# A change to a kernel

A Trainium2 kernel in raw Bass. Each change is traced through the code before it is run; then its result is given, and at the end why.

## The inputs

The reference program's inputs, by name, type and shape:

~~~text
x: float32 [8, 100, 256]
ctx_512: float32 [8, 361, 128]
L0_attn_Wk: float32 [256, 256]
L0_attn_bk: float32 [256]
L0_attn_Wv: float32 [256, 1024]
L0_attn_bv: float32 [1024]
L0_attn_Wf: float32 [1024, 256]
L0_attn_bf: float32 [256]
L0_xattn_Wq: float32 [256, 256]
L0_xattn_bq: float32 [256]
L0_xattn_Wk: float32 [128, 256]
L0_xattn_bk: float32 [256]
L0_xattn_Wv: float32 [128, 256]
L0_xattn_bv: float32 [256]
L0_ffn_W_shared: float32 [256, 256]
L0_ffn_b_shared: float32 [256]
L0_ffn_W_experts: float32 [8, 256, 256]
L0_ffn_b_experts: float32 [8, 256]
L0_ffn_W_router: float32 [8, 256]
L0_ffn_b_router: float32 [8]
L1_attn_w_qkv: float32 [768, 256]
L1_attn_w_proj: float32 [256, 256]
L1_attn_b_proj: float32 [256]
L1_xattn_Wq: float32 [256, 256]
L1_xattn_bq: float32 [256]
L1_xattn_Wk: float32 [128, 256]
L1_xattn_bk: float32 [256]
L1_xattn_Wv: float32 [128, 256]
L1_xattn_bv: float32 [256]
L1_xattn_Wo: float32 [256, 256]
L1_xattn_bo: float32 [256]
L1_ffn_centroids: float32 [8, 256]
L1_ffn_routing_bias: float32 [8]
L1_ffn_Wfc_r: float32 [8, 1024, 256]
L1_ffn_Wproj_r: float32 [8, 256, 1024]
L1_ffn_Wfc_sh: float32 [2, 1024, 256]
L1_ffn_Wproj_sh: float32 [2, 256, 1024]
L2_attn_w_qkv: float32 [256, 768]
L2_attn_b_qkv: float32 [768]
L2_attn_w_proj: float32 [256, 256]
L2_attn_b_proj: float32 [256]
L2_xattn_Wq: float32 [256, 1024]
L2_xattn_Wk: float32 [128, 1024]
L2_xattn_Wv: float32 [128, 1024]
L2_xattn_Wo: float32 [1024, 256]
L2_xattn_bo: float32 [256]
L2_ffn_w1_w: float32 [1024, 256]
L2_ffn_w1_s: float32 [1024]
L2_ffn_w2_w: float32 [1024, 256]
L2_ffn_w2_s: float32 [1024]
L2_ffn_h1_w: float32 [1024, 1024]
L2_ffn_h1_s: float32 [1024]
L2_ffn_h2_w: float32 [1024, 1024]
L2_ffn_h2_s: float32 [1024]
L2_ffn_w3_w: float32 [256, 1024]
L2_ffn_w3_s: float32 [256]
L3_attn_Wq: float32 [256, 256]
L3_attn_Wk: float32 [256, 64]
L3_attn_Wv: float32 [256, 64]
L3_attn_Wo: float32 [256, 256]
L3_xattn_Wq: float32 [256, 256]
L3_xattn_Wkv: float32 [512, 128]
L3_xattn_Wo: float32 [256, 256]
L3_ffn_gru_w_ih: float32 [3072, 256]
L3_ffn_gru_w_hh: float32 [3072, 1024]
L3_ffn_expr_w: float32 [1024, 256]
L3_ffn_ctx_w: float32 [1024, 256]
L3_ffn_ctx_b: float32 [1024]
L3_ffn_gate_w: float32 [8, 512, 256]
L3_ffn_up_w: float32 [8, 512, 256]
L3_ffn_down_w: float32 [8, 256, 512]
L3_ffn_shared_gate_w: float32 [512, 256]
L3_ffn_shared_up_w: float32 [512, 256]
L3_ffn_shared_down_w: float32 [256, 512]
~~~

## The kernel

This version passes the check below. Parts that the changes do not touch are left out, as marked.

~~~python
from contextlib import ExitStack, contextmanager
import numpy as np
import concourse.bass as bass
from concourse import mybir
F32 = mybir.dt.float32
I32 = mybir.dt.int32
ACT = mybir.ActivationFunctionType
ALU = mybir.AluOpType
AX = mybir.AxisListType.X
B, S, D, E = 8, 100, 256, 8
T = B * S
P = 128
C = D // P
# ... lines 14 to 18 left out
F1, E1 = 1024, 10
F2 = 1024
F3, E3 = 512, 9
G, ED = 1024, 128
HALF = T // 2
TILES = -(-T // P)
EPS = 1e-5
MASKED = -1e30
# ... lines 27 to 34 left out
WA, WA_N = packing(
# ... lines 36 to 45 left out
WC, WC_N = packing(
    ("wq", C * 512), ("wqs", C * 512), ("wk", C * 512), ("wks", C * 512), ("wv", C * 512), ("wo", 4 * D),
    ("x_wq", C * 512), ("x_wk", 512), ("x_wv", 512), ("x_wo", 4 * D))
AT_WA = 0
# ... lines 50 to 55 stand in the diff
ARENA = 43400
assert WB_N + WC_N <= AT_WORK and AT_W12 + 4096 <= ARENA
KINDS = dict(A=("first", "whole", "mixture", "turned", "cross"), B=("causal", "wide"), C=("band", "cross"))
ROUNDS = dict(causal=1, wide=8, first=1, whole=1, mixture=0, turned=1, cross=4, band=1)
TILES_OF = dict(causal=2, wide=8, first=2, whole=1, mixture=0, turned=1, cross=8, band=2)
MASKED_TILES = dict(causal=2, wide=0, first=2, whole=0, mixture=0, turned=0, cross=0, band=2)
SCALED = dict(causal=0, wide=8, first=0, whole=0, mixture=0, turned=1, cross=0, band=0)
PEAKS = dict(causal=0, wide=8, first=0, whole=1, mixture=0, turned=1, cross=0, band=0)
# ... lines 64 to 73 stand in the diff
        self.before, self.now = dict(d_evac=2, a_evac=2), {}
        self.lap, self.per, self.parity = None, {}, {"d": 0, "a": 0}
    def add(self, key, n=1):
        self.now[key] = self.now.get(key, 0) + n
        return self.now[key]
    def got(self, key):
        return self.now.get(key, 0)
    def value(self, key, n):
        value = self.before.get(key, 0) + n
        assert value > 0, (key, value)
        if self.lap is not None and self.per.get(key, 0):
            return self.lap * self.per[key] + value
        return value
    def wait(self, key, n):
        self.eng.wait_ge(self.sems[key], self.value(key, n))
    def next(self, key, n=1):
        self.wait(key, self.add(key, n))
    @contextmanager
    def laps(self, laps, per):
        for key, n in self.now.items():
            self.before[key] = self.before.get(key, 0) + n
        self.now, self.per = {}, per
        with self.eng.Fori(0, laps) as lap:
            self.lap = lap
            yield lap
        wrong = {key: n for key, n in self.now.items() if per.get(key) != n}
        assert not wrong, (wrong, self.now)
        for key, n in per.items():
            self.before[key] = self.before.get(key, 0) + laps * n
        self.now, self.lap, self.per = {}, None, {}
def build(nc, dram, out):
    with ExitStack() as ctx:
        def sb(name, shape):
            return ctx.enter_context(nc.sbuf_tensor(name, shape, F32))
        def scratch(name, shape):
            return nc.dram_tensor(name, shape, F32, kind="Internal").ap()
        X = sb("X", [S, B * D])
        XN = sb("XN", [S, B * D])
        XNT = sb("XNT", [P, C, T])
        const = sb("const_sb", [P, CONST_N])
        arena = sb("arena", [P, ARENA])
        stats = sb("stats", [S, B, 8])
        rstd = sb("rstd", [S, 2 * B])
        gates = sb("gates", [S, E1, B])
        gate_now = sb("gate_now", [S, B])
        idle = sb("idle", [S, 96])
        idle_g = sb("idle_g", [S, 1])
        small = sb("small", [S, 16, B, E])
# ... lines 122 to 125 left out
        peaks2 = sb("peaks2", [S, 3, 4, 2])
        rbias = sb("rbias", [S, E])
        banks = ctx.enter_context(nc.psum_tensor("banks", [P, 8, 512], F32))
# ... lines 129 to 134 stand in the diff
            if len(dims) == 1:
                a = a.rearrange("p (k n) -> p k n", k=dims[0])
            return a
        def cst(name):
            at, n = CONST[name]
            return const[:, at:at + n]
        ident, ones, ones8 = cst("ident"), cst("ones"), cst("ones8")[0:1, :]
        h0T = arena[:, AT_WORK:AT_WORK + 6400].rearrange("p (f t) -> p f t", f=8)
        h1T = arena[:, AT_WORK + 6400:AT_WORK + 12800].rearrange("p (f t) -> p f t", f=8)
        fc = arena[:, AT_FW:AT_FW + 2048].rearrange("p (k f) -> p k f", k=2)
        pj = arena[:, AT_FW + 2048:AT_FW + 4096].rearrange("p (f d) -> p f d", f=8)
# ... lines 146 to 149 left out
        w3s = arena[:, 6144:6400]
        s2 = arena[:, 6400:6432].rearrange("p (m f) -> p m f", m=4)
        y2 = arena[:, 6656:6656 + 2 * D].rearrange("p (i d) -> p i d", i=2)
# ... lines 153 to 158 stand in the diff
            nonlocal g0
            a = arena[:, g0:g0 + n]
            g0 += n
# ... lines 162 to 181 left out
        prod = arena[0:S, 5120:5120 + G]
# ... lines 183 to 263 left out
        names = (
            "d_full", "d_evac", "a_full", "a_evac",
            "xn", "root_in", "root_out", "gate_d", "gate_e", "turn0", "turn1", "v_step", "a_step", "silu", "phase", "raw",
            "gates0", "gates1", "pre", "rz_done", "n_in", "n_done", "h_new", "h_turned", "xw0", "xw1", "l_x0", "l_x1", "l_whh",
# ... lines 268 to 274 stand in the diff
        block = ctx.enter_context(nc.Block())
        RING = {"d": 4, "a": 6}
        MARK = {}
# ... lines 278 to 280 left out
        def before(table, ph, i, own=0):
# ... lines 282 to 315 left out
        def _(pe):
            n = Count(pe, sem)
            def open_unit(ring):
                n.wait(ring + "_evac", n.got(ring + "_evac") - 1)
                bank = RING[ring] + n.parity[ring]
                n.parity[ring] ^= 1
                return banks[:, bank, :], n.add(ring + "_evac")
            def evacuated(ring, unit=None):
# ... lines 324 to 329 stand in the diff
                    last = nc.tensor.transpose(u[:, c * S:(c + 1) * S], src[:, c * P:(c + 1) * P], ident[0:S, 0:S])
                full(ring, last)
                return k
            def tokens(ring, parts, cols, bias=None):
# ... lines 334 to 341 left out
            def wait(name, value):
                if passed.get(name, 0) < value:
                    pe.wait_ge(sem[name], value)
                    passed[name] = value
            opened, ring, held = [0, 0], [1], []
            def open_m(*key):
# ... lines 348 to 350 left out
                if opened[e]:
                    wait("m_evac%d" % e, opened[e])
# ... lines 353 to 355 left out
            def need(*key):
                _, _, evac, value = unit_of(key)
                wait(evac, value)
            def turn_group(ph, s, g):
                wait("ln", norms_before(ph, s, g) + 1)
# ... lines 361 to 651 left out
            def wide_step(ph, i, r, e):
# ... lines 653 to 685 left out
                if 0 <= p - 1 < 8 * B:
# ... lines 687 to 693 left out
                    for c, (lo, hi) in enumerate(EXACT):
                        for jj in range(2):
                            head = 2 * u + jj
                            last = nc.tensor.matmul(wide_out[0][64 * jj:64 * jj + 64, columns_of(u % 4)],
                                                    vW[0:hi - lo, j % 2, c, 64 * head:64 * head + 64],
                                                    pTw[0:hi - lo, (p - 1) % 2, jj, columns_of(c)], start=c == 0, stop=c == KC - 1,
                                                    skip_group_check=True)
# ... lines 701 to 704 left out
            def stream(ph):
                for i in range(-3, items_of(ph) + 2):
                    if i == (-1 if ph == "C" else -3):
                        wait("set_done", 1 + "ABC".index(ph))
                    now, then = kind_of(ph, i), kind_of(ph, i + 1)
                    past, later = kind_of(ph, i - 1), kind_of(ph, i + 2)
# ... lines 711 to 757 left out
                wait("t_free", before(TILES_OF, ph, items_of(ph)))
                wait("sc_free", before(ROUNDS, ph, items_of(ph)))
                for e in range(2):
                    wait("m_evac%d" % e, opened[e])
            pe.wait_ge(sem["l_const"], 16)
            pe.wait_ge(sem["psum_set"], 1)
            u, full_ = open_m("A", "causalT")
            nc.tensor.transpose(u[0:S, 0:S], cst("causal")[0:S, :], ident[0:S, 0:S]).then_inc(sem[full_], 1)
# ... lines 766 to 773 left out
            def all_features(ring, parts, half):
                u, k = open_unit(ring)
                for i, (w, x) in enumerate(parts):
                    last = nc.tensor.matmul(u[:, 0:HALF], w, x[:, half * HALF:(half + 1) * HALF],
                                            start=i == 0, stop=i == len(parts) - 1)
                full(ring, last)
                return k
            def down(hid, w, chunks):
                for b in range(B):
                    tokens("d", [(hid[:, f, b * S:(b + 1) * S], w[:, f, :]) for f in range(chunks)], D)
            def router_rows(w):
                u, _ = open_unit("d")
                for b in range(B):
                    for kk in range(C):
                        last = nc.tensor.matmul(u[0:S, b * E:(b + 1) * E], XNT[:, kk, b * S:(b + 1) * S], w[:, kk, :],
                                                start=kk == 0, stop=kk == C - 1)
                full("d", last)
# ... lines 791 to 805 stand in the diff
            pe.wait_ge(sem["l_w2"], 48)
            for f in range(8):
                for half in range(2):
                    all_features("a", [(w1[:, kk, f * P:(f + 1) * P], XNT[:, kk, :]) for kk in range(C)], half)
# ... lines 810 to 823 left out
            pe.wait_ge(sem["l_wc"], 16)
# ... lines 825 to 828 left out
            def input_gates(i):
                rows = min(P, T - i * P)
                for q in range(6):
                    ring = "ad"[q % 2]
# ... lines 833 to 854 left out
            def gates(i, c, blocks, opens=False):
# ... lines 856 to 890 left out
        def _(act):
            n = Count(act, sem)
            def take():
                n.next("a_full")
                bank = RING["a"] + n.parity["a"]
                n.parity["a"] ^= 1
                n.add("a_evac")
                return banks[:, bank, :]
            def evac(dst, rows, cols, func=ACT.Copy, scale=1.0):
                nc.scalar.activation(dst, like(dst, take()[0:rows, 0:cols]), func, scale=scale).then_inc(sem["a_evac"], 1)
            def taken(*key):
                u, full_, evac_, value = unit_of(key)
# ... lines 903 to 1018 left out
            def stream(ph):
                nc.scalar.preload_act_table(ACT.Exp)
                for i in range(-3, items_of(ph) + 2):
                    if i == (-1 if ph == "C" else -3):
                        act.wait_ge(sem["set_done"], 1 + "ABC".index(ph))
                    now, then = kind_of(ph, i), kind_of(ph, i + 1)
                    past, later = kind_of(ph, i - 1), kind_of(ph, i + 2)
                    if ph == "A" and i == 0:
                        act.wait_ge(sem["l_wa"], 32)
# ... lines 1028 to 1072 left out
            stream("A")
            def turned_all():
                for b in range(B):
                    evac(XNT[:, :, b * S:(b + 1) * S], P, 2 * S)
# ... lines 1077 to 1090 stand in the diff
            for f in range(8):
                for half in range(2):
                    if 2 * f + half >= 2:
                        n.wait("d_evac", 2 * f + half - 1)
                    u = take()
                    nc.scalar.activation(silu2[:, half, :], u[:, 0:HALF], ACT.Silu, scale=s2[:, 0, f:f + 1]
                                         ).then_inc(sem["a_evac"], 1)
            for i in range(16):
                dst = h1T if i < 8 else h0T
                for half in range(2):
                    u = take()
                    nc.scalar.activation(dst[:, i % 8, half * HALF:(half + 1) * HALF], u[:, 0:HALF], ACT.Gelu,
                                         scale=s2[:, 2 + i // 8, i % 8:i % 8 + 1]).then_inc(sem["a_evac"], 1)
# ... lines 1104 to 1132 left out
            n.wait("gate_d", n.add("gate_d"))
            nc.scalar.activation(small[:, 12, :, 0], small[:, 11, :, 0], ACT.Exp).then_inc(sem["gate_e"], 1)
            n.add("gate_e")
            n.add("d_evac")
            with n.laps(E3, LAP_F3):
                for i in range(8):
                    n.wait("d_evac", i - 1)
                    u = take()
                    nc.scalar.activation(silu3[:, i % 2, :], u[:, 0:HALF], ACT.Silu).then_inc(sem["a_evac"], 1)
        @block.vector
        def _(dve):
            n = Count(dve, sem)
            steps = [0]
            def step(ins):
                steps[0] += 1
                ins.then_inc(sem["v_step"], 1)
                dve.wait_ge(sem["v_step"], steps[0])
# ... lines 1150 to 1152 left out
            def signal(key, by=1):
                signals[0] += 1
                nc.vector.memset(idle[:, signals[0]:signals[0] + 1], 0.0).then_inc(sem[key], by)
            @contextmanager
            def laps(count, per):
                dve.sem_clear(sem["v_step"])
                steps[0] = 0
                with n.laps(count, per) as lap:
                    yield lap
                    settle()
                    dve.sem_clear(sem["v_step"])
                    steps[0] = 0
            def take():
                n.next("d_full")
                bank = RING["d"] + n.parity["d"]
                n.parity["d"] ^= 1
                n.add("d_evac")
                return banks[:, bank, :]
            def emptied(last):
                last.then_inc(sem["d_evac"], 1)
            def own():
                n.wait("d_evac", n.got("d_evac"))
            def kernel_rows(u, chunks, width=S):
                return u[:, 0:chunks * width].rearrange("p (k s) -> p k s", k=chunks)
            def evac(dst, rows, cols):
                emptied(nc.vector.tensor_copy(dst, like(dst, take()[0:rows, 0:cols])))
            def inverse_root(y, x, t):
# ... lines 1180 to 1182 left out
                for _ in range(3):
                    if x.shape[1] == 1:
                        step(nc.vector.scalar_tensor_tensor(t, y, x, y, ALU.mult, ALU.mult))
                    else:
                        step(nc.vector.tensor_tensor(t, y, y, ALU.mult))
# ... lines 1188 to 1194 stand in the diff
                rank = cst("rank")[0:S, :].unsqueeze(1).to_broadcast([S, nb, E])
                hot = (8, 9)
                for r in range(2):
                    step(nc.vector.tensor_reduce(col(2), score, AX, ALU.max))
                    step(nc.vector.tensor_tensor(t(3), score, wide_(col(2)), ALU.is_equal))
                    step(nc.vector.tensor_tensor(t(4), t(3), rank, ALU.mult))
                    step(nc.vector.tensor_reduce(col(5), t(4), AX, ALU.max))
                    step(nc.vector.tensor_tensor(t(hot[r]), t(4), wide_(col(5)), ALU.is_equal))
                    step(nc.vector.tensor_tensor(t(6), t(hot[r]), value, ALU.mult))
# ... lines 1204 to 1215 stand in the diff
            def taken(*key):
                u, full_, evac_, value = unit_of(key)
                dve.wait_ge(sem[full_], value)
                return u, evac_
            def emptied_now(last, *key):
                _, _, evac_, value = unit_of(key)
                last.then_inc(sem[evac_], 1)
                dve.wait_ge(sem[evac_], value)
# ... lines 1224 to 1233 left out
            def rotated(dst, key, scale, shift):
                rotations[0] += 1
                turn_c, turn_s = turn[:, rotations[0] % 2, 0:4 * S], turn[:, rotations[0] % 2, 4 * S:]
                for part, (name, t) in enumerate((("cos", turn_c), ("sin", turn_s))):
                    u, _ = taken(*key, part)
# ... lines 1239 to 1242 left out
            def group_work(ph, i, r):
                for s, kind in enumerate(KINDS[ph]):
                    for g in range(2):
# ... lines 1246 to 1250 left out
                        if kind == "mixture" and (at_, r) == (0, 3):
                            u, _ = taken(ph, s, g, "router")
# ... lines 1253 to 1303 left out
            def divided(ph, i):
                kind, oT = kind_of(ph, i), mem[ph]["oT"]
                if kind == "whole":
                    u, _ = taken(ph, "pv", i)
                    xs = X[:, (i % B) * D:(i % B + 1) * D]
# ... lines 1309 to 1315 left out
            def add_out(ph, i):
                u, _ = taken(ph, "out", i)
                xs = X[:, (i % B) * D:(i % B + 1) * D]
# ... lines 1319 to 1331 left out
            def expert_pair(ph, i, j):
                b = i % B
                xs = X[:, b * D:(b + 1) * D]
                u, _ = taken(ph, "expert", i, j)
# ... lines 1336 to 1376 left out
            def stream(ph):
                for i in range(-3, items_of(ph) + 2):
                    if i == (-1 if ph == "C" else -3):
                        dve.wait_ge(sem["set_done"], 1 + "ABC".index(ph))
                    now, then, past = kind_of(ph, i), kind_of(ph, i + 1), kind_of(ph, i - 1)
# ... lines 1382 to 1422 left out
            nc.vector.memset(stats[:, :, :], 0.0).then_inc(sem["d_evac"], 2)
            nc.vector.memset(small[:, :, :, :], 0.0).then_inc(sem["a_evac"], 2)
            nc.vector.memset(banks[:, 6:8, 4 * S:416], 0.0).then_inc(sem["psum_set"], 1)
            settle()
            dve.wait_ge(sem["l_x"], 16)
# ... lines 1428 to 1430 left out
            dve.wait_ge(sem["l_const"], 16)
# ... lines 1432 to 1434 left out
            def norm_all():
# ... lines 1436 to 1444 left out
                                                   rstd[:, b:b + 1], ALU.subtract, ALU.mult)
                last.then_inc(sem["xn"], 1)
                n.next("xn")
# ... lines 1448 to 1475 stand in the diff
            dve.wait_ge(sem["l_wb"], 16 * 4)
            stream("B")
            phase_over()
            norm_all()
            dve.wait_ge(sem["l_w2"], 48)
# ... lines 1481 to 1487 left out
            for b in range(B):
                xs = X[:, b * D:(b + 1) * D]
# ... lines 1490 to 1498 left out
            n.wait("a_evac", n.got("a_evac"))
# ... lines 1500 to 1549 left out
            for b in range(B):
# ... lines 1551 to 1559 left out
                n.wait("a_evac", n.add("a_evac", 2))
                step(nc.vector.tensor_tensor(prod, ex, ex, ALU.mult))
                step(nc.vector.tensor_reduce(dots[:, 1, b, :], eight(prod), AX, ALU.add))
                nc.vector.tensor_tensor(prod, ex, rb, ALU.mult).then_inc(sem["R_used"], 1)
# ... lines 1564 to 1587 left out
            nc.vector.tensor_reduce(t7, g3, AX, ALU.add).then_inc(sem["root_in"], 1)
# ... lines 1589 to 1594 left out
            nc.vector.tensor_reduce(pen[:, 8:9], gsq.rearrange("p b q -> p (b q)"), AX, ALU.add).then_inc(sem["pen_in"], 1)
            emptied(nc.vector.tensor_scalar(pen[:, 9:10], take()[0:S, 0:1], 1.0 / T, 1.0, ALU.mult, ALU.add))
            own()
# ... lines 1598 to 1603 stand in the diff
                for f in range(4):
                    for half in range(2):
                        n.next("a_evac")
                        emptied(nc.vector.tensor_tensor(h3[:, f, half * HALF:(half + 1) * HALF], take()[:, 0:HALF],
# ... lines 1608 to 1612 left out
        def _(pool):
            steps = [0]
            def step(ins):
                steps[0] += 1
                ins.then_inc(sem["g_step"], 1)
                pool.wait_ge(sem["g_step"], steps[0])
# ... lines 1619 to 1638 left out
            pool.wait_ge(sem["l_const"], 16)
# ... lines 1640 to 1644 left out
            nc.gpsimd.memset(idle_g[:, :], 0.0).then_inc(sem["set_done"], 1)
            for g in range(2):
                norm_group("A", 0, g)
                pool.wait_ge(sem["ln"], g + 1)
                for b in range(4 * g, 4 * g + 4):
                    xs = X[:, b * D:(b + 1) * D]
                    last = nc.gpsimd.tensor_tensor(xs, xs, XN[:, b * D:(b + 1) * D], ALU.add)
                last.then_inc(sem["doubled"], 1)
            pool.wait_ge(sem["l_wa"], 32)
            step(nc.gpsimd.tensor_scalar(yq, wa("y_bq"), 0.25, None, ALU.mult))
            step(nc.gpsimd.tensor_scalar(yk, wa("y_bk"), kone[:, :], None, ALU.add))
            nc.gpsimd.memset(idle_g[:, :], 0.0).then_inc(sem["y_set"], 1)
            for s in range(1, len(KINDS["A"])):
# ... lines 1658 to 1663 stand in the diff
            pool.wait_ge(sem["l_wb"], 16 * 4)
# ... lines 1665 to 1670 stand in the diff
            for g in range(2):
                norm_group("C", 0, g)
            pool.wait_ge(sem["set_open"], 1)
            presets("C")
            step(nc.gpsimd.memset(vS.rearrange("p b (j e) -> p (b j) e", j=4)[:, :, HD:], 1.0))
            nc.gpsimd.memset(idle_g[:, :], 0.0).then_inc(sem["set_done"], 1)
# ... lines 1677 to 1679 left out
        def _(sp):
            def load(dst, name, s, n=16):
                sp.dma_start(dst, dram[name]).then_inc(sem[s], n)
            load(const[:, :], "const", "l_const")
            sp.dma_start(X[:, :].rearrange("s (b d) -> s b d", b=B), dram["x"].rearrange("b s d -> s b d")).then_inc(sem["l_x"], 16)
            n = Count(sp, sem)
            first_end = WA["x_wq"][0]
            sp.dma_start(arena[:, 0:first_end], dram["WA"][:, 0:first_end]).then_inc(sem["l_wa0"], 16)
            def row_of(name):
                at_, n_ = WA[name]
                return dram["WA"][0:1, at_:at_ + n_]
            f_at, f_n = WA["f_b"]
            for b in range(4):
                sp.dma_start(f_b4[32 * b:32 * b + 9, :], dram["WA"][0:9, f_at:f_at + f_n]).then_inc(sem["l_small"], 16)
# ... lines 1694 to 1702 left out
            sp.dma_start(arena[:, first_end:WA_USED], dram["WA"][:, first_end:WA_USED]).then_inc(sem["l_wa"], 16)
            sp.wait_ge(sem["l_wa"], 16)
            wo_at = WA["y_wo"][0]
            sp.dma_start(arena[16:17, wo_at:wo_at + D], row_of("r_y_bo")).then_inc(sem["l_wa"], 16)
            sp.dma_start(cent[:, :], dram["centroids"]).then_inc(sem["l_rb"], 16)
            sp.dma_start(rbias[:, :], dram["routing_bias"].partition_broadcast(S)).then_inc(sem["l_rb"], 16)
            turned_rows = turned.rearrange("b (c p s) -> b p c s", c=C, p=P)
            turned_back = turned.rearrange("b (s d) -> b s d", s=S)
            for b in range(B):
                _, _, evac_, value = unit_of(("A", "pv", 3 * B + b))
                sp.wait_ge(sem[evac_], value)
                sp.dma_start(turned_rows[b], XNT[:, :, columns_of(b)]).then_inc(sem["o_turn"], 16)
                sp.wait_ge(sem["o_turn"], 16 * b + 16)
                if b >= 2:
# ... lines 1717 to 1723 stand in the diff
                         bias_of("r_bv").rearrange("o (h e) -> (o h) e", h=H)[:, 0:HD].partition_broadcast(P)).then_inc(sem["l_wb"], 16)
            sp.dma_start(xbo_row, bias_of("r_x_bo")).then_inc(sem["l_wb"], 16)
# ... lines 1726 to 1738 stand in the diff
            sp.wait_ge(sem["phase"], 3)
            load(arena[:, 6400:6432], "s2", "l_w2")
            load(arena[:, 4096:6144], "w3", "l_w3")
            sp.dma_start(w3s[0:S, :], dram["w3s"].partition_broadcast(S)).then_inc(sem["l_w3"], 16)
            def load_last_pair():
                load(arena[:, AT_WC:AT_WC + WC_N], "WC", "l_wc")
                sp.dma_start(mem["C"]["ctx"], ctx_rows).then_inc(sem["l_ctxs"], 16)
                sp.wait_ge(sem["l_wc"], 16)
# ... lines 1747 to 1752 left out
                at_wo, _ = WC["wo"]
# ... lines 1754 to 1757 left out
            for i in range(16):
                if i >= 4:
                    sp.wait_ge(sem["a_evac"], MARK["slots"][i - 4])
# ... lines 1761 to 1774 left out
            for i in range(TILES):
                rows = min(P, T - i * P)
                sp.wait_ge(sem["a_evac"], MARK["xw"]["a_evac"] + 3 * i + 3)
                sp.wait_ge(sem["d_evac"], MARK["xw"]["d_evac"] + 3 * i + 3 + (i > 0))
# ... lines 1779 to 1783 left out
            for i in range(2):
                for j in range(4):
                    sp.dma_start(xin[32 * j:32 * j + B, i], x_rows[i, j]).then_inc(sem["l_x%d" % i], 16)
# ... lines 1787 to 1811 left out
                sp.wait_ge(sem["a_evac"], e * LAP_F3["a_evac"] + MARK["F3"]["a_evac"])
                sp.wait_ge(sem["d_evac"], e * LAP_F3["d_evac"] + MARK["F3"]["d_evac"] - 8)
                sp.dma_start(arena[:, AT_FW:AT_FW + 2048], gus[bass.ds(e, 1)].rearrange("o p n -> (o p) n")).then_inc(sem["l_gu"], 16)
                sp.wait_ge(sem["d_evac"], e * LAP_F3["d_evac"] + MARK["F3"]["d_evac"])
# ... lines 1816 to 1837 left out
def constants():
# ... lines 1839 to 1848 left out
    return dict(
        ident=np.eye(P, dtype=np.float32), rank=np.tile(E - np.arange(E, dtype=np.float32), (P, 1)),
        causal=np.where(i[None] <= i[:, None], 0, MASKED).astype(np.float32),
# ... lines 1852 to 1854 left out
def layouts(a):
# ... lines 1856 to 1898 left out
    return dict(
        const=pack(CONST, CONST_N, constants()), x=a["x"], ctxT=context.reshape(B * CTX, NKP),
        WA=pack(WA, WA_N, wa), WB=pack(WB, WB_N, wb), WC=pack(WC, WC_N, wc),
        centroids=rows_first(a["L1_ffn_centroids"].T), routing_bias=a["L1_ffn_routing_bias"],
        fc=stack(list(a["L1_ffn_Wfc_r"]) + list(a["L1_ffn_Wfc_sh"])),
        pj=stack(list(a["L1_ffn_Wproj_r"]) + list(a["L1_ffn_Wproj_sh"])),
# ... lines 1905 to 1910 left out
def kernel(**inputs):
# ... lines 1912 to 1915 left out
    dram = {name: nc.dram_tensor(name, m.shape, F32, kind="ExternalInput").ap() for name, m in arrays.items()}
# ... lines 1917 to 1919 left out
~~~

## The check

Each version is built for the chip and then run in the instruction-level simulator with its race detector on. The run must end, and the outputs must be finite and agree with the reference within bounds. A version can fail by a data race, a semaphore race, a deadlock, NaN or inf, wrong values, a read of memory that it has not written, or a refusal by the build. The simulator fills memory that was never written with NaN and refuses most reads of bytes that still belong to an earlier tile.

## Change 1, to the kernel above

~~~diff
--- before.py
+++ after.py
@@ -50,6 +50,9 @@
 AT_WB = 0
 AT_WC = WB_N
 AT_WORK = 21500
+AT_PAIRS = 15300
+AT_FW2 = 27900
+AT_PJ3 = 31996
 AT_FW = 34300
 AT_WORK2 = 38396
 AT_W12 = 39304
@@ -64,10 +67,9 @@
 WA_USED = WA["r_a_bv"][0]
 WB_USED = WB["r_bv"][0]
 SMALL_LOADS = 10
-LAP_F1 = dict(d_evac=8, a_evac=16)
+PAIR_TILES = (T * 2 + E * (P - 1)) // P
 LAP_F3 = dict(d_evac=16, a_evac=8)
-for per in (LAP_F1, LAP_F3):
-    per.update(d_full=per["d_evac"], a_full=per["a_evac"])
+LAP_F3.update(d_full=LAP_F3["d_evac"], a_full=LAP_F3["a_evac"])
 class Count:
     def __init__(self, eng, sems):
         self.eng, self.sems = eng, sems
@@ -129,6 +131,8 @@
         turned = scratch("turned", (B, D * S))
         history = scratch("history", (B, S, G))
         xw = scratch("xw", (T, 3 * G))
+        pair_rows = scratch("pair_rows", (PAIR_TILES * P, D))
+        pair_outs = scratch("pair_outs", (PAIR_TILES * P, D))
         def cut(pack, base, name, *dims):
             at, n = pack[name]
             a = arena[:, base + at:base + at + n]
@@ -153,6 +157,36 @@
         silu2 = arena[:, AT_WORK2:AT_WORK2 + 800].rearrange("p (r t) -> p r t", r=2)
         gu3 = arena[:, AT_FW:AT_FW + 2048].rearrange("p (u k f) -> p u k f", u=2, k=2)
         dn3 = arena[:, AT_FW + 2048:AT_FW + 3072].rearrange("p (f d) -> p f d", f=4)
+        def block_of(at_, *dims):
+            n_ = int(np.prod(dims))
+            names_ = "abc"[:len(dims)]
+            a = arena[:, at_:at_ + n_]
+            return a if len(dims) == 1 else a.rearrange("p (%s) -> p %s" % (" ".join(names_), " ".join(names_)), **dict(zip(names_[:-1], dims)))
+        up_at = (AT_W12, AT_FW, AT_FW2)
+        down_at = (AT_W12 + 2048, AT_FW + 2048, AT_PJ3)
+        up_w = [block_of(a_, 2, 1024) for a_ in up_at]
+        down_w = [block_of(a_, 8, D) for a_ in down_at]
+        held_down = block_of(AT_FW2 + 2048, 8, D)
+        pair_x = block_of(AT_PAIRS, 3, D)
+        pair_xT = block_of(AT_PAIRS + 768, 2, C, P)
+        pair_h = block_of(AT_PAIRS + 1280, 2, 8, P)
+        pair_y = block_of(AT_PAIRS + 3328, 2, D)
+        at_sort = AT_PAIRS + 3840
+        earlier = arena[0:S, at_sort:at_sort + S]
+        below = arena[0:S, at_sort + 100:at_sort + 164].rearrange("p (e k) -> p e k", e=E)
+        steps_of = arena[0:S, at_sort + 164:at_sort + 172]
+        tile_no = arena[0:1, at_sort + 172:at_sort + 196]
+        chosen = arena[0:S, at_sort + 196:at_sort + 260].rearrange("p (b e) -> p b e", b=B)
+        place = arena[0:S, at_sort + 260:at_sort + 324].rearrange("p (b e) -> p b e", b=B)
+        work8 = arena[0:S, at_sort + 324:at_sort + 388].rearrange("p (b e) -> p b e", b=E)
+        count8 = arena[0:S, at_sort + 388:at_sort + 428].rearrange("p (k e) -> p k e", e=E)
+        rows_f = arena[0:S, at_sort + 428:at_sort + 444].rearrange("p (k b) -> p k b", k=2)
+        rows_i = arena[0:S, at_sort + 444:at_sort + 460].bitcast(I32)
+        tiles_c = arena[0:1, at_sort + 460:at_sort + 652].rearrange("p (t e) -> p t e", e=E)
+        tiles_f = arena[0:1, at_sort + 652:at_sort + 676]
+        tiles_i = arena[0:1, at_sort + 676:at_sort + 700].bitcast(I32)
+        pair_back = arena[0:S, AT_W12:AT_W12 + 16 * D].rearrange("p (b k d) -> p b k d", b=B, k=2)
+        assert at_sort + 700 <= AT_WORK
         whh = arena[:, 0:24576].rearrange("p (u j g n) -> p u j g n", u=8, j=4, g=3)
         g0 = 30720
         def gru(n):
@@ -268,7 +302,10 @@
             "pen_in", "R_used", "zeroed",
             "m_full0", "m_full1", "m_evac0", "m_evac1", "sc_full", "sc_free", "t_full", "t_masked", "t_free", "t_free_d", "ln", "known", "rotated", "set_open", "set_done", "y_set", "psum_set", "g_step", "peaks", "scaled", "divided", "gelu", "gates_ready", "doubled",
             "l_ctxs", "l_wo", "l_wa0", "l_small",
-            "l_const", "l_x", "l_wa", "l_wb", "l_wc", "l_fc", "l_pj", "l_rb", "l_w2", "l_s0", "l_s1",
+            "picked", "placed", "tiles_known", "zero_set", "xt_full", "xt_evac", "y_ready",
+            "l_zero", "l_sorted", "l_up0", "l_up1", "l_up2", "l_down0", "l_down1", "l_down2", "l_held", "l_shared",
+            "l_px0", "l_px1", "l_px2", "l_py0", "l_py1", "l_back0", "l_back1", "l_back2", "l_back3",
+            "l_const", "l_x", "l_wa", "l_wb", "l_wc", "l_rb", "l_w2", "l_s0", "l_s1",
             "l_s2", "l_s3", "l_w3", "l_gru", "l_cw", "l_h0", "l_h1", "l_gu", "l_dn", "l_ew", "l_R0", "l_R1",
             "o_turn", "l_out")
         sem = {name: ctx.enter_context(nc.semaphore(name)) for name in names}
@@ -324,6 +361,7 @@
                 n.wait(ring + "_evac", n.got(ring + "_evac") if unit is None else unit)
             def full(ring, last):
                 last.then_inc(sem[ring + "_full"], 1)
+                n.add(ring + "_full")
             def turn_rows(ring, src, chunks):
                 u, k = open_unit(ring)
                 for c in range(chunks):
@@ -791,15 +829,74 @@
             turn_all()
             pe.wait_ge(sem["l_rb"], 32)
             router_rows(cent[:, :].rearrange("p (k e) -> p k e", k=C))
-            MARK["F1"] = {key: n.value(key, n.got(key)) for key in ("d_evac", "a_evac")}
-            with n.laps(E1, LAP_F1) as e:
-                pe.wait_ge(sem["l_fc"], 16 * e + 16)
+            def features(w, units):
+                for i in units:
+                    k = all_features("a", [(w[:, kk, i // 2 * P:i // 2 * P + P], XNT[:, kk, :]) for kk in range(C)], i % 2)
+                return n.value("a_full", k)
+            def sort_pairs(k):
+                pe.wait_ge(sem["picked"], k)
+                u, _ = open_unit("d")
+                nc.tensor.matmul(u[0:S, 0:B * E], earlier, chosen.rearrange("p b e -> p (b e)"), start=True, stop=False, skip_group_check=True)
+                for b in range(B - 1):
+                    later = u[0:S, (b + 1) * E:B * E].rearrange("p (b e) -> p b e", e=E)
+                    nc.tensor.matmul(later, ones[0:S, 0:S], chosen[:, b, :].unsqueeze(1).to_broadcast([S, B - 1 - b, E]),
+                                     start=False, stop=b == B - 2, skip_group_check=True)
+                for b in range(B):
+                    last = nc.tensor.matmul(u[0:S, B * E:B * E + E], ones[0:S, 0:S], chosen[:, b, :], start=b == 0, stop=b == B - 1,
+                                            skip_group_check=True)
+                full("d", last)
+            def turn_pairs(t):
+                pe.wait_ge(sem["l_px%d" % (t % 3)], 16 * (t // 3 + 1))
+                if t >= 2:
+                    pe.wait_ge(sem["xt_evac"], t - 1)
+                for kk in range(C):
+                    last = nc.tensor.transpose(banks[:, t % 2, kk * P:kk * P + P], pair_x[:, t % 3, kk * P:kk * P + P], ident)
+                last.then_inc(sem["xt_full"], 1)
+            def pairs_up(t):
+                pe.wait_ge(sem["xt_evac"], t + 1)
+                pe.wait_ge(sem["l_up%d" % (t % 3)], 16 * (t // 3 + 1))
+                for half in range(2):
+                    u, k = open_unit("a")
+                    for q in range(4):
+                        f = 4 * half + q
+                        for kk in range(C):
+                            last = nc.tensor.matmul(u[:, q * P:q * P + P], up_w[t % 3][:, kk, f * P:f * P + P], pair_xT[:, t % 2, kk, :],
+                                                    start=kk == 0, stop=kk == C - 1, skip_group_check=True)
+                    full("a", last)
+                MARK["up"].append(n.value("a_full", k))
+                return k
+            def pairs_down(t, k):
+                evacuated("a", k)
+                pe.wait_ge(sem["l_down%d" % (t % 3)], 16 * (t // 3 + 1))
+                u, k = open_unit("d")
                 for f in range(8):
-                    for half in range(2):
-                        all_features("a", [(fc[:, kk, f * P:(f + 1) * P], XNT[:, kk, :]) for kk in range(C)], half)
-                evacuated("a")
-                pe.wait_ge(sem["l_pj"], 16 * e + 16)
-                down(h0T, pj, 8)
+                    last = nc.tensor.matmul(u[:, 0:D], pair_h[:, t % 2, f, :], down_w[t % 3][:, f, :], start=f == 0, stop=f == 7)
+                full("d", last)
+                MARK["down"].append(n.value("d_full", k))
+            MARK["up"], MARK["down"] = [], []
+            pe.wait_ge(sem["l_shared"], 16)
+            features(up_w[1], range(8))
+            sort_pairs(1)
+            MARK["shared1_up"] = features(up_w[1], range(8, 16))
+            evacuated("a")
+            pe.wait_ge(sem["l_shared"], 32)
+            down(h0T, down_w[1], 8)
+            MARK["shared1_down"] = n.value("d_full", n.got("d_evac"))
+            pe.wait_ge(sem["l_held"], 16)
+            MARK["shared2_up"] = features(up_w[2], range(16))
+            turn_pairs(0)
+            ups = []
+            RING["a"] = 2
+            for t in range(PAIR_TILES + 1):
+                if t + 1 < PAIR_TILES:
+                    turn_pairs(t + 1)
+                if t < PAIR_TILES:
+                    ups.append(pairs_up(t))
+                if t >= 1:
+                    pairs_down(t - 1, ups[t - 1])
+            RING["a"] = 6
+            pe.wait_ge(sem["l_held"], 32)
+            down(h0T, held_down, 8)
             pe.wait_ge(sem["l_wb"], 16 * 4)
             stream("B")
             turn_all()
@@ -1077,14 +1174,20 @@
             turned_all()
             act.wait_ge(sem["raw"], 1)
             nc.scalar.activation(small[:, 0:2], small[:, 14:16], ACT.Sigmoid).then_inc(sem["raw"], 1)
+            def features(units):
+                for i in units:
+                    evac(h0T[:, i // 2, i % 2 * HALF:i % 2 * HALF + HALF], P, HALF, ACT.Gelu)
+            features(range(16))
             n.wait("gate_d", n.add("gate_d"))
             nc.scalar.activation(small[:, 12, :, 0], small[:, 11, :, 0], ACT.Exp).then_inc(sem["gate_e"], 1)
             n.add("gate_e")
-            n.add("d_evac")
-            with n.laps(E1, LAP_F1):
-                for f in range(8):
-                    for half in range(2):
-                        evac(h0T[:, f, half * HALF:(half + 1) * HALF], P, HALF, ACT.Gelu)
+            features(range(16))
+            RING["a"] = 2
+            for t in range(PAIR_TILES):
+                for half in range(2):
+                    evac(pair_h[:, t % 2, 4 * half:4 * half + 4, :].rearrange("p f t -> p (f t)"), P, 512, ACT.Gelu)
+            RING["a"] = 6
+            n.add("d_evac", 2 + 8 + PAIR_TILES + 8)
             stream("B")
             turned_all()
             act.wait_ge(sem["l_w2"], 48)
@@ -1188,7 +1291,7 @@
                         step(nc.vector.tensor_tensor(t, t, x, ALU.mult))
                     step(nc.vector.tensor_scalar(t, t, -0.5, 1.5, ALU.mult, ALU.add))
                     step(nc.vector.tensor_tensor(y, y, t, ALU.mult))
-            def top_two(nb, value, score, gate, ready):
+            def pick_two(nb, value, score):
                 t = lambda i: small[:, i, 0:nb, :]
                 col = lambda i: small[:, i, 0:nb, 0:1]
                 wide_ = lambda a: a.to_broadcast([S, nb, E])
@@ -1204,12 +1307,21 @@
                     step(nc.vector.tensor_reduce(col(7 if r == 0 else 10), t(6), AX, ALU.add))
                     if r == 0:
                         step(nc.vector.scalar_tensor_tensor(score, t(hot[0]), MASKED, score, ALU.mult, ALU.add))
+            def shares(nb):
+                t = lambda i: small[:, i, 0:nb, :]
+                col = lambda i: small[:, i, 0:nb, 0:1]
                 nc.vector.tensor_tensor(col(11), col(10), col(7), ALU.subtract).then_inc(sem["gate_d"], 1)
                 n.add("gate_d")
                 n.next("gate_e")
                 step(nc.vector.tensor_scalar(col(2), col(12), 1.0, None, ALU.add))
                 step(nc.vector.reciprocal(col(5), col(2)))
                 step(nc.vector.tensor_tensor(col(7), col(12), col(5), ALU.mult))
+            def top_two(nb, value, score, gate, ready):
+                t = lambda i: small[:, i, 0:nb, :]
+                col = lambda i: small[:, i, 0:nb, 0:1]
+                wide_ = lambda a: a.to_broadcast([S, nb, E])
+                pick_two(nb, value, score)
+                shares(nb)
                 step(nc.vector.tensor_tensor(t(3), t(8), wide_(col(5)), ALU.mult))
                 step(nc.vector.tensor_tensor(t(4), t(9), wide_(col(7)), ALU.mult))
                 ready(nc.vector.tensor_tensor(gate, t(3), t(4), ALU.add))
@@ -1448,28 +1560,96 @@
                 n.add("a_evac", B)
             def phase_over():
                 signal("phase")
+            def experts(lap_gate):
+                step(nc.vector.tensor_copy(gate_now[:, :].unsqueeze(1), gates[:, bass.ds(lap_gate, 1), :]))
+            def weighted():
+                for b in range(B):
+                    xs = X[:, b * D:(b + 1) * D]
+                    emptied(nc.vector.scalar_tensor_tensor(xs, take()[0:S, 0:D], gate_now[:, b:b + 1], xs, ALU.mult, ALU.add))
+            def sort_tables():
+                rank = cst("rank")[0:S, :]
+                nc.vector.tensor_scalar(earlier, cst("causal")[0:S, :], -1.0, None, ALU.is_lt)
+                nc.vector.tensor_tensor(below, rank.unsqueeze(1).to_broadcast([S, E, E]), rank.unsqueeze(2).to_broadcast([S, E, E]), ALU.is_gt)
+                nc.vector.tensor_scalar(steps_of, rank, float(P), -float(P), ALU.mult, ALU.add)
+                for k in range(3):
+                    last = nc.vector.tensor_scalar(tile_no[:, k * E:k * E + E], rank[0:1], -1.0, float(E * (k + 1)), ALU.mult, ALU.add)
+                step(last)
+            def pairs_chosen():
+                nc.vector.tensor_tensor(chosen, small[:, 8], small[:, 9], ALU.add).then_inc(sem["picked"], 1)
+            def pairs_placed():
+                u = take()
+                count, tiles, first, end, base = (count8[:, k] for k in range(5))
+                step(nc.vector.tensor_copy(count, u[0:S, B * E:B * E + E]))
+                step(nc.vector.tensor_tensor(work8, count.unsqueeze(2).to_broadcast([S, E, E]), steps_of.unsqueeze(1).to_broadcast([S, E, E]),
+                                             ALU.is_gt))
+                step(nc.vector.tensor_reduce(tiles, work8, AX, ALU.add))
+                step(nc.vector.tensor_tensor(work8, below, tiles.unsqueeze(1).to_broadcast([S, E, E]), ALU.mult))
+                step(nc.vector.tensor_reduce(first, work8, AX, ALU.add))
+                step(nc.vector.tensor_scalar(base, first, float(P), None, ALU.mult))
+                emptied(nc.vector.tensor_tensor(place, u[0:S, 0:B * E].rearrange("p (b e) -> p b e", b=B),
+                                                base.unsqueeze(1).to_broadcast([S, B, E]), ALU.add))
+                own()
+                for k in range(2):
+                    step(nc.vector.tensor_tensor(work8, place, small[:, 8 + k], ALU.mult))
+                    step(nc.vector.tensor_reduce(rows_f[:, k, :], work8, AX, ALU.add))
+                nc.vector.tensor_copy(rows_i, rows_f.rearrange("p k b -> p (k b)")).then_inc(sem["placed"], 1)
+                step(nc.vector.tensor_tensor(end, first, tiles, ALU.add))
+                step(nc.vector.tensor_tensor(tiles_c, end[0:1].unsqueeze(1).to_broadcast([1, 24, E]),
+                                             tile_no.unsqueeze(2).to_broadcast([1, 24, E]), ALU.is_le))
+                step(nc.vector.tensor_reduce(tiles_f, tiles_c, AX, ALU.add))
+                step(nc.vector.tensor_scalar(tiles_f, tiles_f, float(E - 1), None, ALU.min))
+                nc.vector.tensor_copy(tiles_i, tiles_f).then_inc(sem["tiles_known"], 1)
+            def shared_rows():
+                for b in range(B):
+                    xs = X[:, b * D:(b + 1) * D]
+                    emptied(nc.vector.tensor_tensor(xs, xs, take()[0:S, 0:D], ALU.add))
+                own()
+            def pair_tiles():
+                def turned(t):
+                    dve.wait_ge(sem["xt_full"], t + 1)
+                    nc.vector.tensor_copy(pair_xT[:, t % 2].rearrange("p k t -> p (k t)"), banks[:, t % 2, 0:D]).then_inc(sem["xt_evac"], 1)
+                turned(0)
+                for t in range(PAIR_TILES + 1):
+                    if t + 1 < PAIR_TILES:
+                        turned(t + 1)
+                    if t >= 1:
+                        k = t - 1
+                        u = take()
+                        if k >= 2:
+                            dve.wait_ge(sem["l_py%d" % (k % 2)], 16 * (k // 2))
+                        emptied(nc.vector.tensor_copy(pair_y[:, k % 2], u[:, 0:D]))
+                        signal("y_ready")
+            def pairs_back(then):
+                for g in range(4):
+                    dve.wait_ge(sem["l_back%d" % g], 64)
+                    for k in range(2):
+                        for b in range(2 * g, 2 * g + 2):
+                            xs = X[:, b * D:(b + 1) * D]
+                            last = nc.vector.scalar_tensor_tensor(xs, pair_back[:, b, k, :], small[:, 5 + 2 * k, b, 0:1], xs, ALU.mult, ALU.add)
+                        step(last)
+                    for b in range(2 * g, 2 * g + 2):
+                        then(b)
             phase_over()
             norm_all()
             step(nc.vector.tensor_tensor(X[:, :], X[:, :], XN[:, :], ALU.add))
+            sort_tables()
             dve.wait_ge(sem["l_rb"], 32)
             u = take()
             raw = u[0:S, 0:B * E].rearrange("p (b e) -> p b e", b=B)
             step(nc.vector.tensor_copy(small[:, 14], raw))
             emptied(nc.vector.tensor_tensor(small[:, 15], raw, rbias[:, :].unsqueeze(1).to_broadcast([S, B, E]), ALU.add))
             n.wait("d_evac", n.got("d_evac"))
-            nc.vector.memset(gates[:, E:E1, :], 1.0).then_inc(sem["raw"], 1)
+            signal("raw")
             dve.wait_ge(sem["raw"], 2)
-            top_two(B, small[:, 0], small[:, 1], gates[:, 0:E, :].rearrange("p e b -> p b e"), step)
-            def experts(lap_gate):
-                step(nc.vector.tensor_copy(gate_now[:, :].unsqueeze(1), gates[:, bass.ds(lap_gate, 1), :]))
-            def weighted():
-                for b in range(B):
-                    xs = X[:, b * D:(b + 1) * D]
-                    emptied(nc.vector.scalar_tensor_tensor(xs, take()[0:S, 0:D], gate_now[:, b:b + 1], xs, ALU.mult, ALU.add))
-            with laps(E1, LAP_F1) as e:
-                experts(e)
-                weighted()
-                own()
+            pick_two(B, small[:, 0], small[:, 1])
+            pairs_chosen()
+            pairs_placed()
+            shares(B)
+            shared_rows()
+            pair_tiles()
+            shared_rows()
+            pairs_back(lambda b: None)
+            n.add("a_evac", 32 + 2 * PAIR_TILES)
             phase_over()
             for b in range(B):
                 statistics(b)
@@ -1598,6 +1778,7 @@
             step(nc.vector.tensor_scalar(t(0), t(6), pen[:, 9:10], None, ALU.mult))
             step(nc.vector.tensor_copy(t(1), t(0)))
             top_two(B, small[:, 0], small[:, 1], gates[:, 0:E, :].rearrange("p e b -> p b e"), step)
+            step(nc.vector.memset(gates[:, E:E1, :], 1.0))
             phase_over()
             with laps(E3, LAP_F3) as e:
                 experts(e)
@@ -1658,6 +1839,14 @@
                 for g in range(2):
                     norm_group("A", s, g)
             pool.wait_ge(sem["phase"], 1)
+            step(nc.gpsimd.memset(pair_y[:, 0], 0.0))
+            nc.gpsimd.memset(idle_g[:, :], 0.0).then_inc(sem["zero_set"], 1)
+            pool.wait_ge(sem["l_zero"], 16)
+            pool.wait_ge(sem["placed"], 1)
+            for b in range(B):
+                for k in range(2):
+                    nc.gpsimd.indirect_dma_start(pair_rows[:, :], bass.IndirectOffsetOnAxis(ap=rows_i[:, k * B + b:k * B + b + 1], axis=0),
+                                                 XN[:, b * D:(b + 1) * D], None).then_inc(sem["l_sorted"], 16)
             head_ones = mem["B"]["vC"].rearrange("p u (h e) -> p (u h) e", e=32)[:, :, HD:]
             step(nc.gpsimd.memset(head_ones, 1.0))
             step(nc.gpsimd.memset(mem["B"]["tops"], 0.0))
@@ -1665,6 +1854,13 @@
             step(nc.gpsimd.tensor_scalar(cbq, wb("bq"), 0.25, None, ALU.mult))
             step(nc.gpsimd.tensor_scalar(cbk, wb("bk"), kone[:, :], None, ALU.add))
             nc.gpsimd.memset(idle_g[:, :], 0.0).then_inc(sem["set_done"], 1)
+            for i in range(2):
+                pool.wait_ge(sem["l_py%d" % i], 16 * ((PAIR_TILES + 1 - i) // 2))
+            for b in range(B):
+                for k in range(2):
+                    nc.gpsimd.indirect_dma_start(pair_back[:, b, k, :], None, pair_outs[:, :],
+                                                 bass.IndirectOffsetOnAxis(ap=rows_i[:, k * B + b:k * B + b + 1], axis=0)
+                                                 ).then_inc(sem["l_back%d" % (b // 2)], 16)
             for s in range(2):
                 for g in range(2):
                     norm_group("B", s, g)
@@ -1717,7 +1913,19 @@
                     _, full_, _, value = unit_of(("A", "oR", 3 * B + b - 2))
                     sp.wait_ge(sem[full_], value)
                 sp.dma_start(XN[:, b * D:(b + 1) * D], turned_back[b]).then_inc(sem["turn%d" % (b % 2)], 16)
+            fcs = dram["fc"].rearrange("(e p) n -> e p n", e=E1)
+            pjs = dram["pj"].rearrange("(e p) n -> e p n", e=E1)
+            words = lambda at_, n_: arena[:, at_:at_ + n_]
             sp.wait_ge(sem["phase"], 1)
+            sp.dma_start(words(up_at[1], 2048), fcs[E]).then_inc(sem["l_shared"], 16)
+            sp.wait_ge(sem["l_shared"], 16)
+            sp.dma_start(words(down_at[1], 2048), pjs[E]).then_inc(sem["l_shared"], 16)
+            sp.dma_start(words(up_at[2], 2048), fcs[E + 1]).then_inc(sem["l_held"], 16)
+            sp.wait_ge(sem["l_held"], 16)
+            sp.dma_start(words(AT_FW2 + 2048, 2048), pjs[E + 1]).then_inc(sem["l_held"], 16)
+            sp.wait_ge(sem["zero_set"], 1)
+            sp.dma_start(pair_rows.rearrange("(t p) d -> p t d", p=P), pair_y[:, 0].unsqueeze(1).to_broadcast([P, PAIR_TILES, D])
+                         ).then_inc(sem["l_zero"], 16)
             sp.dma_start(arena[:, 0:WB_USED], dram["WB"][:, 0:WB_USED]).then_inc(sem["l_wb"], 16)
             bias_of = lambda name: dram["WB"][0:1, WB[name][0]:WB[name][0] + WB[name][1]]
             sp.dma_start(vbv.rearrange("p (h e) -> p h e", h=H),
@@ -1726,13 +1934,44 @@
             sp.dma_start(mem["B"]["ctx"], ctx_rows).then_inc(sem["l_ctxs"], 16)
             sp.wait_ge(sem["l_wb"], 48)
             sp.dma_start(arena[16:17, WB["wo"][0]:WB["wo"][0] + D], bias_of("r_bo")).then_inc(sem["l_wb"], 16)
-            fcs = dram["fc"].rearrange("(e p) n -> e p n", e=E1)
-            pjs = dram["pj"].rearrange("(e p) n -> e p n", e=E1)
-            with sp.Fori(0, E1) as e:
-                sp.wait_ge(sem["a_evac"], e * LAP_F1["a_evac"] + MARK["F1"]["a_evac"])
-                sp.dma_start(arena[:, AT_FW:AT_FW + 2048], fcs[bass.ds(e, 1)].rearrange("o p n -> (o p) n")).then_inc(sem["l_fc"], 16)
-                sp.wait_ge(sem["d_evac"], e * LAP_F1["d_evac"] + MARK["F1"]["d_evac"])
-                sp.dma_start(arena[:, AT_FW + 2048:AT_FW + 4096], pjs[bass.ds(e, 1)].rearrange("o p n -> (o p) n")).then_inc(sem["l_pj"], 16)
+            def expert_of(t):
+                return sp.value_load(tiles_i[0:1, t:t + 1], min_val=0, max_val=E - 1)
+            def load_up(t):
+                if t >= 1:
+                    sp.wait_ge(sem["a_full"], MARK["shared1_up"] if t == 1 else MARK["shared2_up"] if t == 2 else MARK["up"][t - 3])
+                sp.dma_start(words(up_at[t % 3], 2048), fcs[bass.ds(expert_of(t), 1)].rearrange("o p n -> (o p) n")
+                             ).then_inc(sem["l_up%d" % (t % 3)], 16)
+            def load_down(t):
+                if t == 1:
+                    sp.wait_ge(sem["d_full"], MARK["shared1_down"])
+                if t >= 3:
+                    sp.wait_ge(sem["d_full"], MARK["down"][t - 3])
+                sp.dma_start(words(down_at[t % 3], 2048), pjs[bass.ds(expert_of(t), 1)].rearrange("o p n -> (o p) n")
+                             ).then_inc(sem["l_down%d" % (t % 3)], 16)
+            def load_rows(t):
+                if t >= 3:
+                    sp.wait_ge(sem["xt_full"], t - 2)
+                sp.dma_start(pair_x[:, t % 3], pair_rows[t * P:t * P + P]).then_inc(sem["l_px%d" % (t % 3)], 16)
+            def store_rows(t):
+                sp.wait_ge(sem["y_ready"], t + 1)
+                sp.dma_start(pair_outs[t * P:t * P + P], pair_y[:, t % 2]).then_inc(sem["l_py%d" % (t % 2)], 16)
+            sp.wait_ge(sem["tiles_known"], 1)
+            load_up(0)
+            load_down(0)
+            load_up(1)
+            load_down(1)
+            sp.wait_ge(sem["l_sorted"], 16 * 16)
+            for t in range(3):
+                load_rows(t)
+            for t in range(PAIR_TILES + 2):
+                if t + 2 < PAIR_TILES:
+                    load_up(t + 2)
+                if t + 3 < PAIR_TILES:
+                    load_rows(t + 3)
+                if t + 2 < PAIR_TILES:
+                    load_down(t + 2)
+                if t >= 2:
+                    store_rows(t - 2)
             sp.wait_ge(sem["phase"], 2)
             load(arena[:, AT_W12:AT_W12 + 2048], "w1", "l_w2")
             load(arena[:, AT_W12 + 2048:AT_W12 + 4096], "w2", "l_w2")
~~~

### Trace

1. The diff, hunk by hunk.
- Offsets: AT_PAIRS 15300, AT_FW2 27900 and AT_PJ3 31996 are new.
- LAP_F1 goes. PAIR_TILES = (1600 + 8*127)//128 = 20.
- New DRAM `pair_rows` and `pair_outs`, and arena views for three weight slots, a held projection, pair tiles, sort tables and `pair_back`.
- Semaphore names are added; `l_fc` and `l_pj` go.
- PE `full` also counts `_full`. The ten-lap FFN becomes shared, sort and 20 pair tiles, with banks 0-1 for transposes and RING["a"] = 2 (banks 2-3).
- ACT has matching evacuations and a new `d_evac` sum.
- DVE: `top_two` is split; sort, placement, copies and weighted return are added; the gates memset moves before F3.
- Pool: zero fill, 16 scatters, 16 gathers.
- SP: shared loads, zero store, then expert loads by register and row loads and stores.

2. Space. The pair block runs 768 + 512 + 2048 + 512 = 3840 words, so at_sort = 19140 and the end is 19840, below 21500. WC_N is 5120+1024+1024+512+512+1024 = 9216, so the older assert gives WB_N <= 12284 and the WB load ends below 15300. h0T is 21500..27900; FW2 27900..29948; held 29948..31996; PJ3 31996..34044; FW 34300..38396; W12 39304..43400. These are disjoint. Whether `mem["B"]`'s ctx, vC and tops, filled during this stage, avoid 15300..21500, 27900..34044 and 39304..43400 is in lines left out. They stay open.

3. Sort values. `earlier` is causal < -1, which is 1 where column > row, so the matmul counts earlier tokens of the same b. `later` adds the whole count of b to columns (b+1)*8..64: seven matmuls, the last with one block. Does the third group's start at columns 64:72 harm 0:64? The Trainium skill, PSUM page, says the first matmul of a group clears bits, not data; nothing accumulates into 0:64 afterwards, so the values survive. The earlier adds find their bits set by the first matmul.

4. Tables. rank = 8-e. `below` is rank[k] > rank[e], so k < e. `steps_of` = (7-e)*128, a permutation of 0..896; tiles = ceil(count/128) for counts up to 800. `tile_no` = -(8-e)+8(k+1) = 8k+e, 24 entries. Expert of tile t is the number of e with end <= t, capped at 7. The worst tile total is floor(2616/128) = 20, so places stay below 2560. The two hot masks are disjoint, so no scatter index repeats. The integer copy is exact, and rows_i column k*8+b matches the Pool indices.

5. DVE hazards in `pairs_placed`: each producer is stepped, and `place` is followed by `own()`, which waits its `d_evac`. Is `chosen` safe for PE? `picked` is on that instruction. `rows_i` carries `placed`, `tiles_i` carries `tiles_known`. In `shares`, col 7 is overwritten only after `pick_two`; `pairs_back` reads 5 and 7, the two shares 1/(1+e) and e/(1+e).

6. Ring counts. D units: router 1, sort 1, shared 8, pairs 20, shared 8. ACT adds 2+8+20+8 = 38 and DVE takes 38. A units: 16+16+40 = 72; DVE adds 32+40 = 72. PE opens the same numbers. `n.value("a_full", k)` uses before = 0 for `a_full`, while `a_evac` starts at 2: k counts units, so the mark is exact. In F3 the new `_full` counts meet `per` through LAP_F3.update. Other units there are left out.

7. Shared phases. First 8 A units, sort, 8 more, then down. ACT waits `gate_d` after 16 evacuations; DVE gives `picked` before that and `gate_d` after `placed`, and PE needs only `picked` to go on. No cycle. The second features rewrite h0T: their first `a_full` comes from a matmul issued after the first down, and the skill's TensorE page has matmuls complete in program order. h0T then stays until `held_down`; `pair_h` is separate.

8. Pair loop, t=0: turn 1, up 0 waits `xt_evac` 1 and `l_up0` 16. t=1: turn 2, up 1, down 0. Turn 2 waits `xt_evac` 1, freeing bank 0. DVE's `turned(2)` writes pair_xT slot 0; its `xt_full` 3 comes after up(0) on PE. Middle t=10: turn 11 waits `xt_evac` 10; down 9 waits both halves through k. Last, t=20: only down 19. pair_h slot t%2 is rewritten after up(t), issued after down(t-2). Banks 2-3 alternate as before: earlier users ended at stream A's closing waits.

9. SP against deadlock. Before the loop: up 0, down 0, up 1 after `shared1_up`, down 1 after `shared1_down`, and rows 0..2. SP t=0 issues up 2 after `shared2_up`, rows 3 after `xt_full` 1, down 2. t=1: up 3 waits up[0], down 3 waits down[0], which needs rows 2 and up 1, both issued. t=5: down 7 waits down[4]; that unit needs evacuation of pair 2, which needs store 0, issued at t=2. Generally store t-5 is needed and t-3 has been issued. t=21 issues store 19. No cycle.

10. DMA semaphores. Each of `l_up`, `l_down`, `l_px` and `l_py` has its earlier load consumed before the next issue: for example, load_up(3) follows PE's own wait on `l_up0` 16. `l_py` ends at 160 for both parities: 21//2 = 10 and 20//2 = 10. `l_sorted` is waited only at all 256, `l_back` at 4*16 = 64. No partial count is read.

11. Memory hand-overs. Pool zeroes pair_y slot 0, `zero_set`, SP stores, `l_zero` 16, then scatters; SP waits 256 before loading rows, so pair_rows is fully written. DVE's first write of pair_y lies behind this chain. The gathers into W12 wait both `l_py` totals, which lie behind the last down and so behind all PE reads of slot 0. `signal("y_ready")` follows the copy on the in-order Vector queue; the memset's completion stands for it, as the grouped increments here need. The next W12 load waits `phase` 2, after `pairs_back`.

12. Operands. The FP32 transpose into PSUM, the DVE copies and indirect DMA on Pool are legal. XN is rewritten for B only after the Pool gather waits, behind the scatters. The moved memset fills gate row 8 before F3 reads it.

13. Limits not visible. `idle` has 96 columns and 21 signals are added; the earlier signal count is left out. Forty `value_load` registers on SP depend on an allocator that is not shown. Neither closes nor fails here.

14. Weighing. No printed line gives a fault. The riskiest new access is the gather into `pair_back` over weight slot 0, closed by the Pool waits on `l_py0` and `l_py1`. The open risks are `mem["B"]` overlap, which would be a race, and a build limit on idle columns or registers. The forecast is a pass.

Verdict before the run: it passes the check (chance of passing: 77 in 100).

### Result

The version failed with a data race.

~~~text
RaceCondition: Single-core race (core 0)
WRITE(arena) without proper synchronization with prior op READ(arena) which is DVE instruction #1356, but this WRITE is only synchronized with DVE instructions through #1355.
Prior Instruction I-13097 : DVE TensorScalarPtr wait:S[d_full]>=39 out=[dt.float32@arena_set+21500:[[43400, 128], [1, 400]]] in=[dt.float32@banks_set+2048:[[4096, 128], [1, 400]], dt.float32@arena_set+6408:[[43400, 128], [1, 1]], dt.float32@arena_set+38396:[[43400, 128], [1, 400]]] op0=AluOpType.mult reverse0=False op1=AluOpType.mult reverse1=False apply_transpose=False is_tensor_scalar_addr=False is_scalar_tensor_tensor=True is_tensor_tensor_scan=False negate_second_output=False  update:S[d_evac]++1
Current Instruction I-9883 : ACT Activation wait:S[a_full]>=91 out=[dt.float32@arena_set+38396:[[43400, 128], [1, 400]]] in=[dt.float32@banks_set+3072:[[4096, 128], [1, 400]], 0, dt.float32@arena_set+6401:[[43400, 128], [1, 1]], 0] func=ActivationFunctionType.Silu  update:S[a_evac]++1
~~~

## Trying a fix

ACT's Silu `I-9883` overwrites `silu2` half 0 (38396) while DVE's `I-13097` may still read it. `d_full>=39` is the first unit after change 1's 38; `a_full>=91` is 8 + 72 + 8 + 3, hence `f=1`, `half=0`. There `n.wait("d_evac", 2 * f + half - 1)` asks for `before` + 1. The removed `n.laps(E1, LAP_F1)` had folded `now` into `before`; its replacement `n.add("d_evac", 2 + 8 + PAIR_TILES + 8)` leaves `before` at 2. The wait is therefore for 3, long passed, where 2 + 38 + 1 = 41 is needed. A repair must restore that fold. Folding, rather than offsetting this one wait, also restores the base for left-out waits. PE and DVE lost the same fold, so they receive it too.

~~~diff
--- before.py
+++ after.py
@@ -89,4 +89,8 @@
     def wait(self, key, n):
         self.eng.wait_ge(self.sems[key], self.value(key, n))
+    def fold(self):
+        for key, n in self.now.items():
+            self.before[key] = self.before.get(key, 0) + n
+        self.now = {}
     def next(self, key, n=1):
         self.wait(key, self.add(key, n))
@@ -898,4 +902,5 @@
             pe.wait_ge(sem["l_held"], 32)
             down(h0T, held_down, 8)
+            n.fold()
             pe.wait_ge(sem["l_wb"], 16 * 4)
             stream("B")
@@ -1189,4 +1194,5 @@
             RING["a"] = 6
             n.add("d_evac", 2 + 8 + PAIR_TILES + 8)
+            n.fold()
             stream("B")
             turned_all()
@@ -1651,4 +1657,5 @@
             pairs_back(lambda b: None)
             n.add("a_evac", 32 + 2 * PAIR_TILES)
+            n.fold()
             phase_over()
             for b in range(B):
~~~

ACT's base becomes 40, so the third Silu waits for 41, the evacuation count that `I-13097` brings about; later halves follow in step. The fold emits no instruction and keeps every sum of `before` and `now`, so waits through `got` and `add` keep their values. Only counts from zero move, to the base the removed laps gave. The remaining risk is a second fault in later, left-out stages that this race hid. Chance of passing: 82 in 100.

The patched version passed the check.

The run confirms the repaired order in the simulator with its race detector; the patched version was not run on a chip. The ACT fold cures the fault, gives up no part of the change and adds no order beyond the wait ACT had before it. The try's "must" is too strict: adding 38 to that one wait's number would ask for the same 41. No printed line needs the PE and DVE folds, and no run tested any fold alone. That left-out waits gain from any fold is a guess.

## Why change 1 failed

The rule comes from `Count.value`: a bare number means units since the last fold into `before`. Until the change, the ten-lap loop supplied that fold as a side effect, so ACT's unchanged line counted from the right place. A chip would be exposed too: the Trainium skill's architecture page says that engines synchronise only through semaphores. Wrong values there are possible and depend on timing.

The trace in hindsight. Step 6 stopped short. It summed ACT's 2+8+20+8 = 38 correctly and matched it to DVE, but tested only that engines agree on totals. It never asked which later waits pass a number that is not `n.got(...)`, nor what else the removed `n.laps(E1, LAP_F1)` had done.

The printed code shows it: `laps` ends with `self.now, self.lap, self.per = {}, None, {}`, and after `stream("B")` ACT still calls `n.wait("d_evac", 2 * f + half - 1)`. Step 14's "No printed line gives a fault" is therefore false. The store and load distances of step 9, the tile total of step 4 and the space sums of step 2 hold on recount. The risks ranked in step 14 were not what failed; the patched version keeps those gathers and passed.

To carry over. When a counted loop is unrolled or removed, check what its counter helper reset, and recompute every later wait on the same counter that passes a bare relative number, including waits in lines the change leaves alone.
